# A change to a kernel

A Trainium2 kernel in Tile for eight cores. Each change is traced through the code before it is run; then its result is given, and at the end why.

## The inputs

From the reference program:

~~~python
kernel_name = 'mk_seq_postln_d1_jaxref_r8_f89119'
~~~

The reference program's inputs, by name, type and shape, before any split over the cores:

~~~text
L0_attn_x: bfloat16 [4, 1024, 128]
L0_attn_norm_w: bfloat16 [128]
L0_attn_conv_w: bfloat16 [128, 1, 3]
L0_attn_conv_b: bfloat16 [128]
L0_attn_a: bfloat16 [128]
L0_attn_b: bfloat16 [128]
L0_attn_mlp_norm_w: bfloat16 [128]
L0_attn_w_gate: bfloat16 [128, 512]
L0_attn_b_gate: bfloat16 [512]
L0_attn_w_up: bfloat16 [128, 512]
L0_attn_b_up: bfloat16 [512]
L0_attn_w_down: bfloat16 [512, 128]
L0_attn_b_down: bfloat16 [128]
L0_ffn_gate_w: bfloat16 [64, 128]
L0_ffn_gate_bias: bfloat16 [64]
L0_ffn_Wg: bfloat16 [64, 88, 128]
L0_ffn_Wu: bfloat16 [64, 88, 128]
L0_ffn_Wd: bfloat16 [64, 128, 88]
L0_ffn_Sg: bfloat16 [176, 128]
L0_ffn_Su: bfloat16 [176, 128]
L0_ffn_Sd: bfloat16 [128, 176]
~~~

## The kernel

This version passes the check below.

~~~python
from concourse import mybir
import concourse.bass as bass
from concourse.masks import make_identity
BF = mybir.dt.bfloat16
F32 = mybir.dt.float32
F16 = mybir.dt.float16
F32R = mybir.dt.float32r
A = mybir.AluOpType
AF = mybir.ActivationFunctionType
G = 256
NG = 2
NCH = G // 128
E, I = 64, 88
IH = I // 2
def input_shard_spec():
    return {"L0_attn_x": (("core_a", "core_b"), None, None)}
def kernel(tc, ins, outs):
    nc = tc.nc
    V, S, P, T, SP = nc.vector, nc.scalar, nc.gpsimd, nc.tensor, nc.sync
    i_ = {k.replace("L0_attn_", "").replace("L0_ffn_", ""): v for k, v in ins.items()}
    pid = nc.partition_id(engines=[mybir.EngineType.PE, mybir.EngineType.DVE])
    half = pid % 2
    with (
        tc.sbuf_pool(name="cst", bufs=1) as cp,
        tc.sbuf_pool(name="grp", bufs=2) as gp,
        tc.sbuf_pool(name="mo", bufs=6) as mp,
        tc.psum_pool(name="pa", bufs=2) as pap,
        tc.psum_pool(name="pb", bufs=2) as pbp,
        tc.psum_pool(name="pm", bufs=3) as pmp,
        tc.psum_pool(name="acc", bufs=1) as ap_,
    ):
        def ps(pool, name, shape=(128, 512), dt=F32):
            return pool.tile(list(shape), dt, tag=pool_tag[id(pool)], name=name)
        pool_tag = {id(pap): "pa", id(pbp): "pb", id(pmp): "pm", id(ap_): "acc"}
        xn = cp.tile([128, 1024], BF, name="xn")
        xv = i_["x"][0].rearrange("(c p) d -> p c d", p=128)
        SP.dma_start(out=xn[:, 0:512].rearrange("p (c d) -> p c d", c=4), in_=xv[:, 0:4, :])
        S.dma_start(out=xn[:, 512:1024].rearrange("p (c d) -> p c d", c=4), in_=xv[:, 4:8, :])
        S.preload_act_table(AF.Silu)
        idf = cp.tile([128, 128], F32, name="idf")
        make_identity(nc, idf[:])
        rows = cp.tile([4, 128], BF, name="rows")
        for k, nm in enumerate(["a", "norm_w", "b", "mlp_norm_w"]):
            (S if k == 1 else SP).dma_start(out=rows[k:k + 1, :], in_=i_[nm][:].unsqueeze(0))
        cwt = cp.tile([128, 3], BF, name="cwt")
        P.dma_start(out=cwt[:], in_=i_["conv_w"][:].rearrange("d o k -> d (o k)"))
        w1 = cp.tile([128, 2, 512], BF, name="w1")
        P.dma_start(out=w1[:, 0, :], in_=i_["w_gate"][:])
        P.dma_start(out=w1[:, 1, :], in_=i_["w_up"][:])
        rows2 = cp.tile([8, 128], BF, name="rows2")
        SP.dma_start(out=rows2[0:4, :], in_=i_["b_gate"][:].rearrange("(c p) -> c p", p=128))
        SP.dma_start(out=rows2[4:8, :], in_=i_["b_up"][:].rearrange("(c p) -> c p", p=128))
        cbrow = cp.tile([1, 128], BF, name="cbrow")
        SP.dma_start(out=cbrow[:], in_=i_["conv_b"][:].unsqueeze(0))
        wdn = cp.tile([128, 4, 128], BF, name="wdn")
        SP.dma_start(out=wdn[:], in_=i_["w_down"][:].rearrange("(t p) d -> p t d", p=128))
        bdcol = cp.tile([128, 1], BF, name="bdcol")
        SP.dma_start(out=bdcol[:], in_=i_["b_down"][:].unsqueeze(1))
        WgT = cp.tile([128, E * I], BF, name="WgT")
        WuT = cp.tile([128, E * I], BF, name="WuT")
        SP.dma_start_transpose(out=WgT[:], in_=i_["Wg"][:].flatten_outer_dims())
        SP.dma_start_transpose(out=WuT[:], in_=i_["Wu"][:].flatten_outer_dims())
        WdS = cp.tile([128, 128 * I], BF, name="WdS")
        SP.dma_start(
            out=WdS[:, 0:128 * I - IH],
            in_=bass.AP(tensor=i_["Wd"], offset=0, ap=[[128 * I, E], [IH, 2], [1, 128 * I - IH]]),
        )
        WdV = WdS[:].rearrange("p (h i) -> p h i", i=I)
        mhalf = cp.tile([128, 8], F32, name="mhalf")
        onesf = cp.tile([128, 128], F32, name="onesf")
        onesr = cp.tile([128, 128], F32R, name="onesr")
        oneb = cp.tile([1, G], BF, name="oneb")
        yS = cp.tile([128, 1026], F32R, name="yS")
        U = cp.tile([128, 1024], F32, name="U")
        zc = cp.tile([128, 2], F32, name="zc")
        idr = cp.tile([128, 128], F32R, name="idr")
        idb = cp.tile([128, 128], BF, name="idb")
        idh = cp.tile([128, 128], F16, name="idh")
        cmr = cp.tile([128, 128], F32R, name="cmr")
        ss = cp.tile([128, 8], F32, name="ss")
        v1 = cp.tile([128, 8], F32, name="v1")
        r1 = cp.tile([128, 8], F32, name="r1")
        junk = cp.tile([128, 8, 128], F32, name="junk")
        yn = cp.tile([128, 8, 128], F32R, name="yn")
        cols = cp.tile([128, 4], F32, name="cols")
        scol = cp.tile([128, 1], F32, name="scol")
        bw = cp.tile([128, 1], F32, name="bw")
        ck = cp.tile([128, 3], F32, name="ck")
        dk = cp.tile([128, 3, 128], F32R, name="dk")
        bdf = cp.tile([128, 1], F32, name="bdf")
        nw, w2c = cols[:, 1:2], cols[:, 3:4]
        pows = []
        with tc.manual_schedule(engines={mybir.EngineType.DVE, mybir.EngineType.Pool, mybir.EngineType.Activation, mybir.EngineType.PE}):
            V.memset(mhalf[:], -0.5)
            V.memset(onesf[:], 1.0)
            V.memset(oneb[:], 1.0)
            V.memset(zc[:], 0.0)
            V.tensor_copy(yS[:, 0:1], zc[:, 0:1])
            V.tensor_copy(yS[:, 1025:1026], zc[:, 0:1])
            V.tensor_copy(onesr[:], onesf[:])
            V.tensor_copy(idb[:], idf[:])
            V.tensor_copy(idr[:], idf[:])
            for lo, hi in ((0, 2), (2, 4), (4, 8)):
                for c in range(lo, hi):
                    xc = xn[:, c * 128:(c + 1) * 128]
                    if c % 2:
                        S.activation(junk[:, c, :], xc, AF.Square, accum_out=ss[:, c:c + 1])
                    else:
                        V.scalar_tensor_tensor(junk[:, c, :], xc, 1.0, xc, A.mult, A.mult, accum_out=ss[:, c:c + 1])
                V.tensor_scalar(v1[:, lo:hi], ss[:, lo:hi], 1.0 / 128, 1e-6, A.mult, A.add)
                P.tensor_tensor(r1[:, lo:hi], v1[:, lo:hi], mhalf[:, lo:hi], A.pow)
            cps = ps(pap, "cps", (128, 16), BF)
            T.transpose(cps[:, 0:4], rows[:], idb[0:4, 0:4])
            V.tensor_copy(cols[:], cps[:, 0:4])
            S.activation(scol[:], cols[:, 0:1], AF.Tanh)
            V.tensor_tensor(bw[:], cols[:, 2:3], nw, A.mult)
            V.tensor_scalar(ck[:], cwt[:], nw, None, A.mult)
            yps = [ps(pmp, "yp"), ps(pmp, "yp")]
            def norm_t(c):
                xc = xn[:, c * 128:(c + 1) * 128]
                if c % 2:
                    S.activation(yn[:, c, :], xc, AF.Copy, scale=r1[:, c:c + 1])
                else:
                    V.tensor_scalar(yn[:, c, :], xc, r1[:, c:c + 1], None, A.mult)
            def to_t(c):
                return T.matmul(yps[c // 4][:, (c % 4) * 128:(c % 4 + 1) * 128], lhsT=yn[:, c, :], rhs=idr[:], start=True, stop=True)
            def evac(q):
                o = q * 256
                S.copy(yS[:, 1 + o:1 + o + 256], yps[q // 2][:, o % 512:o % 512 + 256])
            def scan(q):
                o = q * 256
                init = 0.0 if o == 0 else U[:, o - 1:o]
                V.tensor_tensor_scan(U[:, o:o + 256], scol[:].to_broadcast([128, 256]), yS[:, 1 + o:1 + o + 256].bitcast(F32),
                                     init, A.mult, A.add)
            for c in range(4):
                norm_t(c)
                to_t(c)
            evac(0)
            for k in range(3):
                V.tensor_scalar(dk[:, k, :], idf[:], ck[:, k:k + 1], None, A.mult)
            scan(0)
            evac(1)
            XT = ps(pap, "XT")
            for cx in range(4):
                T.matmul(XT[:, cx * 128:(cx + 1) * 128], lhsT=xn[:, bass.ds(half * 512 + cx * 128, 128)], rhs=idb[:], start=True, stop=True)
            for c in range(4, 8):
                norm_t(c)
                yti = to_t(c)
            scan(1)
            evac(2)
            evac(3)
            V.tensor_copy(bdf[:], bdcol[:])
            scan(2)
            V.tensor_scalar(cmr[:], idf[:], 1.0, -1.0 / 128, A.mult, A.add)
            scan(3)
            xTr = cp.tile([128, 512], F32R, name="xTr")
            xti = S.activation(xTr[:], XT[:], AF.Identity, bias=bdf[:])
            pow_last = P.tensor_tensor(v1[:, 0:1], r1[:, 7:8], mhalf[:, 0:1], A.mult)
        with tc.issue_after(pow_last.ins):
            w1r = cp.tile([128, 2, 512], F32R, name="w1r")
            P.tensor_copy(w1r[:, 0, :], w1[:, 0, :])
            P.tensor_copy(w1r[:, 1, :], w1[:, 1, :])
            gwn = cp.tile([64, 128], BF, name="gwn")
            P.dma_start(out=gwn[:], in_=i_["gate_w"][:])
            gb = cp.tile([128, 64], BF, name="gb")
            P.dma_start(out=gb[:], in_=i_["gate_bias"][:].unsqueeze(0).to_broadcast([128, 64]))
            sgu = cp.tile([88, 4, 128], BF, name="sgu")
            P.dma_start(out=sgu[:, 0:2, :], in_=i_["Sg"][:].rearrange("(q p) d -> p q d", p=88))
            P.dma_start(out=sgu[:, 2:4, :], in_=i_["Su"][:].rearrange("(q p) d -> p q d", p=88))
            sdn = cp.tile([128, 176], BF, name="sdn")
            P.dma_start(out=sdn[:], in_=i_["Sd"][:])
            tb = cp.tile([128, 64], F32, name="tb")
            P.iota(tb[:], pattern=[[1, 64]], base=0, channel_multiplier=0, allow_small_or_imprecise_dtypes=True)
            P.tensor_scalar(tb[:], tb[:], -1e-20, 0.0, A.mult, A.add)
            gbh = cp.tile([128, 64], F32, name="gbh")
            P.tensor_scalar(gbh[:], gb[:], 1.0, 0.5, A.mult, A.add)
        cols2 = cp.tile([128, 8], F32, name="cols2")
        wsum = cp.tile([128, 4], F32, name="wsum")
        wjunk = cp.tile([128, 4, 128], BF, name="wjunk")
        wdc = cp.tile([128, 4, 128], F32R, name="wdc")
        gwT = cp.tile([128, 64], F32, name="gwT")
        sguT = cp.tile([128, 4, 88], BF, name="sguT")
        sdT = cp.tile([88, 2, 128], BF, name="sdT")
        PC, PG = (pap, pbp), (pmp, pbp)
        X1, x1, sq, z, C, R2, cc, x2f, xh, wns, RWs = ([None, None] for _ in range(11))
        hs, gus = ([], []), ([], [])
        def wmean(t):
            S.activation(wjunk[:, t, :], wdn[:, t, :], AF.Copy, scale=1.0 / 128, accum_out=wsum[:, t:t + 1])
        def wcenter(t):
            V.tensor_scalar(wdc[:, t, :], wdn[:, t, :], wsum[:, t:t + 1], None, A.subtract)
        def x1_mm(g):
            o = half * 512 + g * G
            X1[g] = ps(PC[g], "X1")
            T.matmul(X1[g][:, 0:G], lhsT=cbrow[:], rhs=oneb[:, 0:G], start=True, stop=False)
            for c in range(NCH):
                T.matmul(X1[g][:, c * 128:(c + 1) * 128], lhsT=xn[:, bass.ds(o + c * 128, 128)], rhs=idb[:], start=False, stop=False)
            for k in range(3):
                T.matmul(X1[g][:, 0:G], lhsT=dk[:, k, :], rhs=yS[:, bass.ds(o + k, G)], start=False, stop=(k == 2))
        def x1_do(g):
            x1[g] = gp.tile([128, G], F32R, name="x1")
            V.scalar_tensor_tensor(x1[g][:], U[:, bass.ds(half * 512 + g * G, G)], bw[:], X1[g][:, 0:G], A.mult, A.add)
            sq[g] = gp.tile([128, G], F32R, name="sq")
            S.activation(sq[g][:], x1[g][:].bitcast(F32), AF.Square)
        def sums(tile_, src):
            for c in range(NCH):
                T.matmul(tile_[:, 256 + 2 * c:258 + 2 * c], lhsT=src[:, c * 128:(c + 1) * 128], rhs=onesr[:, 0:2], start=True, stop=True)
        def rpow(tile_, eps, nm):
            v = gp.tile([128, NCH], F32, name="v" + nm)
            V.tensor_scalar(v[:], tile_[:, 256:256 + 2 * NCH:2], 1.0 / 128, eps, A.mult, A.add)
            r = gp.tile([128, NCH], F32, name="r" + nm)
            P.tensor_tensor(r[:], v[:], mhalf[:, 0:NCH], A.pow)
            return r
        def diag(r, nm):
            dg = gp.tile([128, G], F32R, name="dg" + nm)
            V.tensor_scalar(dg[:, 0:128], idf[:], r[:, 0:1], None, A.mult)
            S.activation(dg[:, 128:256], idf[:], AF.Copy, scale=r[:, 1:2])
            return dg
        def bcast(tile_, dg):
            T.matmul(tile_[:, 0:G], lhsT=onesr[:], rhs=dg[:], start=True, stop=True)
        def z_do(g):
            z[g] = gp.tile([128, G], F32R, name="z")
            V.scalar_tensor_tensor(z[g][:], x1[g][:].bitcast(F32), w2c, X1[g][:, 0:G], A.mult, A.mult)
        def gu_mm(g, t):
            gu = ps(PG[g] if t < 3 else PC[g], "gu")
            T.matmul(gu[:, 0:G], lhsT=w1r[:, 0, t * 128:(t + 1) * 128], rhs=z[g][:], start=True, stop=True)
            T.matmul(gu[:, G:2 * G], lhsT=w1r[:, 1, t * 128:(t + 1) * 128], rhs=z[g][:], start=True, stop=True)
            gus[g].append(gu)
        def h_do(g, t):
            gu = gus[g][t]
            sl = gp.tile([128, G], F32, name="sl", bufs=4)
            S.activation(sl[:], gu[:, 0:G], AF.Silu, bias=cols2[:, t:t + 1])
            h = gp.tile([128, G], F32R, name=f"h{t}")
            V.scalar_tensor_tensor(h[:], gu[:, G:2 * G], cols2[:, 4 + t:5 + t], sl[:], A.add, A.mult)
            hs[g].append(h)
        def c_first(g):
            C[g] = ps(PC[g], "C")
            T.matmul(C[g][:, 0:G], lhsT=cmr[:], rhs=xTr[:, g * G:(g + 1) * G], start=True, stop=False)
            T.matmul(C[g][:, 0:G], lhsT=cmr[:], rhs=x1[g][:], start=False, stop=False)
        def c_h(g, t):
            T.matmul(C[g][:, 0:G], lhsT=wdc[:, t, :], rhs=hs[g][t][:], start=False, stop=(t == 3))
        def sq2_do(g):
            sq[g] = gp.tile([128, G], F32R, name="sq2")
            S.activation(sq[g][:], C[g][:, 0:G], AF.Square)
            cc[g] = gp.tile([128, G], F32, name="cc")
            S.copy(cc[g][:], C[g][:, 0:G])
        def x2_do(g):
            x2f[g] = gp.tile([128, G], F32, name="x2f")
            V.tensor_tensor(x2f[g][:].rearrange("d (c p) -> d p c", c=NCH), cc[g][:].rearrange("d (p c) -> d p c", c=NCH),
                            R2[g][:, 0:G].rearrange("d (p c) -> d p c", c=NCH), A.mult)
            xh[g] = gp.tile([128, G], F16, name="x2h")
            S.copy(xh[g][:], x2f[g][:])
        def router(g):
            LG = ps(PC[g], "LG")
            for c in range(NCH):
                T.matmul(LG[:, c * 64:(c + 1) * 64], lhsT=x2f[g][:, c * 128:(c + 1) * 128], rhs=gwT[:], start=True, stop=True)
            th = gp.tile([128, NCH, 64], F32, name="th")
            S.activation(th[:].rearrange("p c e -> p (c e)"), LG[:, 0:NCH * 64], AF.Tanh, scale=0.5)
            yield "logits"
            ch = gp.tile([128, NCH, 64], F32, name="ch")
            V.scalar_tensor_tensor(ch[:], th[:], 0.5, gbh[:].unsqueeze(1).to_broadcast([128, NCH, 64]), A.mult, A.add)
            sc = gp.tile([128, NCH, 64], F32, name="sc")
            P.tensor_scalar(sc[:], th[:], 0.5, 0.5, A.mult, A.add)
            yield "choice"
            g8 = gp.tile([128, NCH * 8, 8], F32, name="g8")
            for c in range(NCH):
                for q in range(8):
                    V.max(out=g8[:, c * 8 + q, :], in_=ch[:, c, q * 8:(q + 1) * 8])
                    if q % 4 == 3:
                        yield "max"
            gs = gp.tile([128, NCH * 8], F32, name="gs")
            V.tensor_tensor(gs[:], g8[:, :, 0], g8[:, :, 1], A.add)
            yield "gs"
            gt = gp.tile([128, NCH, 8], F32, name="gt")
            gm = gp.tile([128, NCH, 8], F32, name="gm")
            for c in range(NCH):
                V.max(out=gt[:, c, :], in_=gs[:, c * 8:(c + 1) * 8])
            yield "gt"
            for c in range(NCH):
                V.tensor_scalar(gm[:, c, :], gs[:, c * 8:(c + 1) * 8], gt[:, c, 3:4], None, A.is_ge)
            yield "gm"
            mk = gp.tile([128, NCH * 8, 8], F32, name="mk")
            V.tensor_tensor(mk[:], ch[:].rearrange("p c (q e) -> p (c q) e", e=8),
                            gm[:].rearrange("p c q -> p (c q)").unsqueeze(2).to_broadcast([128, NCH * 8, 8]), A.mult)
            mkc = mk[:].rearrange("p (c q) e -> p c (q e)", c=NCH)
            yield "mk"
            P.tensor_tensor(mkc, mkc, tb[:].unsqueeze(1).to_broadcast([128, NCH, 64]), A.add)
            yield "tb"
            t8 = gp.tile([128, NCH, 8], F32, name="t8")
            ww = gp.tile([128, NCH, 64], F32, name="ww")
            wsm = gp.tile([128, NCH], F32, name="wsm")
            for c in range(NCH):
                V.max(out=t8[:, c, :], in_=mkc[:, c, :])
            for c in range(NCH):
                V.scalar_tensor_tensor(ww[:, c, :], mkc[:, c, :], t8[:, c, 7:8], sc[:, c, :], A.is_ge, A.mult,
                                       accum_out=wsm[:, c:c + 1])
            yield "ww"
            V.tensor_scalar(wsm[:], wsm[:], 1e-20, None, A.add)
            yield "wsm"
            wr = gp.tile([128, NCH], F32, name="wr")
            V.reciprocal(wr[:], wsm[:])
            yield "wr"
            wn = gp.tile([128, NCH, 64, 2], BF, name="wn")
            for c in range(NCH):
                V.tensor_scalar(wn[:, c, :, :], ww[:, c, :].unsqueeze(2).to_broadcast([128, 64, 2]), wr[:, c:c + 1], 2.5,
                                A.mult, A.mult)
            wns[g] = wn
            yield "wn"
        warm_tile = ps(ap_, "warm")
        def warm(n):
            for _ in range(n):
                T.matmul(warm_tile[:], lhsT=idb[:], rhs=xn[:, 0:512], start=True, stop=True)
        def router_out(g):
            rw = ps(PC[g], "rw", (128, G), BF)
            for c in range(NCH):
                T.transpose(rw[:, c * 128:(c + 1) * 128], wns[g][:, c, :, :].rearrange("p e q -> p (e q)"), idb[:])
            RW = gp.tile([128, G], BF, name="RW")
            S.copy(RW[:], rw[:])
            RWs[g] = RW
        with tc.manual_schedule(engines={mybir.EngineType.DVE, mybir.EngineType.Activation, mybir.EngineType.PE}):
            x1_mm(0)
            x1_mm(1)
            x1_do(0)
            x1_do(1)
            V.tensor_copy(idh[:], idf[:])
            c2p = ps(pmp, "c2p", (128, 16), BF)
            T.transpose(c2p[:, 0:8], rows2[:], idb[0:8, 0:8])
            V.tensor_copy(cols2[:], c2p[:, 0:8])
            sums(X1[0], sq[0])
            ra = rpow(X1[0], 1e-6, "a")
            sums(X1[1], sq[1])
            rb = rpow(X1[1], 1e-6, "a")
            warm(3)
            wmean(0)
            wmean(1)
            wmean(2)
            dga = diag(ra, "a")
            bcast(X1[0], dga)
            wmean(3)
            wcenter(0)
            gps = ps(pmp, "gps", (128, 64), BF)
            T.transpose(gps[:], gwn[:], idb[0:64, 0:64])
            dgb = diag(rb, "a")
            z_do(0)
            bcast(X1[1], dgb)
            warm(1)
            for t in range(4):
                gu_mm(0, t)
            c_first(0)
            S.copy(gwT[:], gps[:])
            z_do(1)
            for t in range(1, 4):
                wcenter(t)
            for t in range(4):
                h_do(0, t)
            gu_mm(1, 0)
            c_h(0, 0)
            c_h(0, 1)
            gu_mm(1, 1)
            c_h(0, 2)
            c_h(0, 3)
            h_do(1, 0)
            sq2_do(0)
            h_do(1, 1)
            R2[0] = ps(PC[0], "R2")
            sums(R2[0], sq[0])
            ra = rpow(R2[0], 1e-5, "b")
            warm(2)
            gu_mm(1, 2)
            gu_mm(1, 3)
            h_do(1, 2)
            dga = diag(ra, "b")
            c_first(1)
            warm(1)
            c_h(1, 0)
            c_h(1, 1)
            bcast(R2[0], dga)
            h_do(1, 3)
            x2_do(0)
            c_h(1, 2)
            c_h(1, 3)
            warm(2)
            sps = ps(pmp, "sps", (128, 4, 88), BF)
            for q in range(4):
                T.transpose(sps[:, q, :], sgu[:, q, :], idb[0:88, 0:88])
            S.copy(sguT[:], sps[:])
            sq2_do(1)
        everys = [cp.tile([128, 8, NCH * 128], BF, name=f"every{g}") for g in range(NG)]
        out_n = [cp.tile([128, NCH * 128], BF, name=f"out_n{g}") for g in range(NG)]
        NP = 1 + IH // 2
        def up(u):
            g, k = divmod(u, NP)
            x2h, n = xh[g], (128 if k else 88)
            lo = 2 * (k - 1)
            gg, uu = ps(seq[2 * u], "gg"), ps(seq[2 * u + 1], "uu")
            for i in range(2):
                T.matmul(gg[0:n, i * G:(i + 1) * G], lhsT=WgT[:, lo + i::IH] if k else sguT[:, i, :], rhs=x2h[:], start=True, stop=True)
            for i in range(2):
                T.matmul(uu[0:n, i * G:(i + 1) * G], lhsT=WuT[:, lo + i::IH] if k else sguT[:, 2 + i, :], rhs=x2h[:], start=True, stop=True)
            sl = mp.tile([128, 2 * G], BF, name="msl", bufs=8)
            S.activation(sl[0:n, :], gg[0:n, :], AF.Silu)
            src = uu
            if u < 9 or (u % 3 == 1 and u < 2 * NP - 3):
                src = mp.tile([128, 2 * G], BF, name="uc", bufs=8)
                S.copy(src[0:n, :], uu[0:n, :])
            return sl, src
        def m1_do(u, pair):
            n = 128 if u % NP else 88
            m1 = mp.tile([128, 2 * G], BF, name="m1", bufs=14)
            V.tensor_tensor(m1[0:n, :], pair[0][0:n, :], pair[1][0:n, :], A.mult)
            return m1
        m2s = {}
        def scale(u, m1):
            m2 = mp.tile([128, 2 * G], BF, name="m2", bufs=10)
            (P if u % 5 not in (1, 3) and u < 2 * NP - 3 else V).tensor_tensor(
                m2[:].rearrange("p (i t) -> p i t", i=2), m1[:].rearrange("p (i t) -> p i t", i=2),
                RWs[u // NP][:].unsqueeze(1).to_broadcast([128, 2, G]), A.mult)
            m2s[u] = m2
            return m2
        accs = {}
        def down(u, m2):
            g, k = divmod(u, NP)
            n, lo = (128 if k else 88), 2 * (k - 1)
            m2 = m2s.get(u, m2)
            if k == 0:
                accs[g] = ps(ap_, "acc", (128, NCH, 128)) if g == 0 else ps(pap, "accB", (128, NCH, 128))
                for c in range(NCH):
                    T.matmul(accs[g][:, c, :], lhsT=xh[g][:, c * 128:(c + 1) * 128], rhs=idh[:], start=(c == 0), stop=False, skip_group_check=True)
            for i in range(2):
                for c in range(NCH):
                    T.matmul(accs[g][:, c, :], lhsT=m2[0:n, i * G + c * 128:i * G + (c + 1) * 128],
                             rhs=WdV[:, :, lo + i] if k else sdT[:, i, :], start=False, stop=(k == NP - 1 and i == 1), skip_group_check=True)
            if k == NP - 1:
                finish(g)
        def finish(g):
            acc = accs[g]
            st = gp.tile([128, NCH, 6], F32, name="st")
            mv = gp.tile([128, NCH, 2], F32, name="mv")
            for c in range(NCH):
                V.bn_stats(st[:, c, :], acc[:, c, :])
                V.bn_aggr(mv[:, c, :], st[:, c, :])
            vo = gp.tile([128, NCH], F32, name="vo")
            V.tensor_scalar(vo[:], mv[:, :, 1], 1e-5, None, A.add)
            ro = gp.tile([128, NCH], F32, name="ro")
            P.tensor_tensor(ro[:], vo[:], mhalf[:, 0:NCH], A.pow)
            for c in range(NCH):
                V.tensor_scalar(out_n[g][:, c * 128:(c + 1) * 128], acc[:, c, :], mv[:, c, 0:1], ro[:, c:c + 1], A.subtract, A.mult)
        nA = 2 * NP
        seq = ([pmp] * 8 + [pmp, pmp, pmp, pap, pap] * 20)[:nA] + [pmp, pmp, pmp, pbp, pbp] * 20
        pend = []
        lag = 8
        def emit(u):
            return [u, m1_do(u, up(u))]
        pairs, first = {}, 9
        with tc.manual_schedule(engines={mybir.EngineType.PE, mybir.EngineType.DVE}):
            def until(r, name):
                for at in r:
                    if at == name:
                        return
            rA, rB = router(0), router(1)
            until(rA, "logits")
            sps2 = ps(pmp, "sps2", (88, 2, 128), BF)
            for q in range(2):
                T.transpose(sps2[:, q, :], sdn[:, q * 88:(q + 1) * 88], idb[:])
            S.copy(sdT[:], sps2[:])
            warm(2)
            pairs[0] = up(0)
            R2[1] = ps(PC[1], "R2")
            sums(R2[1], sq[1])
            until(rA, "choice")
            until(rA, "max")
            until(rA, "max")
            rb = rpow(R2[1], 1e-5, "b")
            until(rA, "max")
            until(rA, "max")
            pairs[1] = up(1)
            dgb = diag(rb, "b")
            bcast(R2[1], dgb)
            until(rA, "gs")
            pend.append([0, m1_do(0, pairs[0])])
            until(rA, "gt")
            until(rA, "gm")
            x2_do(1)
            until(rA, "mk")
            until(rA, "tb")
            pairs[2] = up(2)
            pend.append([1, m1_do(1, pairs[1])])
            until(rB, "logits")
            pairs[3] = up(3)
            until(rA, "ww")
            until(rB, "choice")
            until(rA, "wsm")
            until(rB, "max")
            until(rA, "wr")
            until(rB, "max")
            until(rA, "wn")
            pairs[4] = up(4)
            router_out(0)
            until(rB, "max")
            until(rB, "max")
            pend.append([2, m1_do(2, pairs[2])])
            scale(*pend[1])
            until(rB, "gs")
            pairs[5] = up(5)
            pend.append([3, m1_do(3, pairs[3])])
            scale(*pend[2])
            until(rB, "gt")
            scale(*pend[3])
            until(rB, "gm")
            pend.append([4, m1_do(4, pairs[4])])
            until(rB, "mk")
            until(rB, "tb")
            scale(*pend[4])
            pairs[6] = up(6)
            down(*pend.pop(0))
            pend.append([5, m1_do(5, pairs[5])])
            scale(*pend[-1])
            until(rB, "ww")
            pairs[7] = up(7)
            down(*pend.pop(0))
            until(rB, "wsm")
            pend.append([6, m1_do(6, pairs[6])])
            scale(*pend[-1])
            until(rB, "wr")
            until(rB, "wn")
            pend.append([7, m1_do(7, pairs[7])])
            scale(*pend[-1])
            pairs[8] = up(8)
            down(*pend.pop(0))
            router_out(1)
            pend.append([8, m1_do(8, pairs[8])])
            scale(*pend[-1])
        lag = 5
        with tc.manual_schedule(engines={mybir.EngineType.PE}):
            for u in range(first, 2 * NP):
                m1 = m1_do(u, up(u))
                if u % NP:
                    scale(u, m1)
                pend.append([u, m1])
                if u == 13:
                    for g in range(NG):
                        P.tensor_copy(everys[g][:, 0, 0:1], RWs[1][:, 0:1])
                if u == 20:
                    lag = 4
                while len(pend) > lag:
                    down(*pend.pop(0))
            while pend:
                down(*pend.pop(0))
        ov = outs[0][:].rearrange("b t d -> (b t) d").rearrange("(r g p c) d -> g p r (c d)", r=8, g=NG, c=NCH)
        with tc.collective(replica_groups=[list(range(8))], shared_outs=[e[:] for e in everys], sems=NG) as cc_:
            for g in range(NG):
                cc_.remote_dma_broadcast_einops(everys[g][:], out_n[g][:], remote_sem=cc_.sems[g], repeat="R p f -> S p R f")
                cc_.wait_inc(cc_.sems[g], 16, acquire=[everys[g][:]])
                SP.dma_start(out=ov[g], in_=everys[g][:])
~~~

## The check

Each version is built for the chip and then run in the instruction-level simulator with its race detector on. The run must end, and the outputs must be finite and agree with the reference within bounds. A version can fail by a data race, a semaphore race, a deadlock, NaN or inf, wrong values, a read of memory that it has not written, or a refusal by the build. The simulator fills memory that was never written with NaN and refuses most reads of bytes that still belong to an earlier tile. Tile gives a tile its slot at its first write; tiles of one tag take their slots in the order in which the code first writes them, while other ready work may be reordered; a deadlock over slots is found when the kernel is built.

## Change 1, to the kernel above

~~~diff
--- before.py
+++ after.py
@@ -329,7 +329,15 @@
             ra = rpow(X1[0], 1e-6, "a")
             sums(X1[1], sq[1])
             rb = rpow(X1[1], 1e-6, "a")
-            warm(3)
+            warm(1)
+            gps = ps(pmp, "gps", (128, 64), BF)
+            T.transpose(gps[:], gwn[:], idb[0:64, 0:64])
+            sps = ps(pmp, "sps", (128, 4, 88), BF)
+            for q in range(4):
+                T.transpose(sps[:, q, :], sgu[:, q, :], idb[0:88, 0:88])
+            sps2 = ps(pmp, "sps2", (88, 2, 128), BF)
+            for q in range(2):
+                T.transpose(sps2[:, q, :], sdn[:, q * 88:(q + 1) * 88], idb[:])
             wmean(0)
             wmean(1)
             wmean(2)
@@ -337,16 +345,16 @@
             bcast(X1[0], dga)
             wmean(3)
             wcenter(0)
-            gps = ps(pmp, "gps", (128, 64), BF)
-            T.transpose(gps[:], gwn[:], idb[0:64, 0:64])
             dgb = diag(rb, "a")
+            S.copy(gwT[:], gps[:])
+            S.copy(sguT[:], sps[:])
+            S.copy(sdT[:], sps2[:])
             z_do(0)
             bcast(X1[1], dgb)
             warm(1)
             for t in range(4):
                 gu_mm(0, t)
             c_first(0)
-            S.copy(gwT[:], gps[:])
             z_do(1)
             for t in range(1, 4):
                 wcenter(t)
@@ -379,10 +387,6 @@
             c_h(1, 2)
             c_h(1, 3)
             warm(2)
-            sps = ps(pmp, "sps", (128, 4, 88), BF)
-            for q in range(4):
-                T.transpose(sps[:, q, :], sgu[:, q, :], idb[0:88, 0:88])
-            S.copy(sguT[:], sps[:])
             sq2_do(1)
         everys = [cp.tile([128, 8, NCH * 128], BF, name=f"every{g}") for g in range(NG)]
         out_n = [cp.tile([128, NCH * 128], BF, name=f"out_n{g}") for g in range(NG)]
@@ -399,7 +403,7 @@
             sl = mp.tile([128, 2 * G], BF, name="msl", bufs=8)
             S.activation(sl[0:n, :], gg[0:n, :], AF.Silu)
             src = uu
-            if u < 9 or (u % 3 == 1 and u < 2 * NP - 3):
+            if u < 13 or (u % 3 == 1 and u < 2 * NP - 3):
                 src = mp.tile([128, 2 * G], BF, name="uc", bufs=8)
                 S.copy(src[0:n, :], uu[0:n, :])
             return sl, src
@@ -457,91 +461,95 @@
                     if at == name:
                         return
             rA, rB = router(0), router(1)
+            def m1s(*us):
+                for u in us:
+                    pend.append([u, m1_do(u, pairs[u])])
+            def sc_(*us):
+                for u in us:
+                    scale(u, dict(map(tuple, pend))[u])
             until(rA, "logits")
-            sps2 = ps(pmp, "sps2", (88, 2, 128), BF)
-            for q in range(2):
-                T.transpose(sps2[:, q, :], sdn[:, q * 88:(q + 1) * 88], idb[:])
-            S.copy(sdT[:], sps2[:])
-            warm(2)
+            warm(1)
             pairs[0] = up(0)
+            until(rA, "wn")
             R2[1] = ps(PC[1], "R2")
             sums(R2[1], sq[1])
-            until(rA, "choice")
-            until(rA, "max")
-            until(rA, "max")
+            pairs[1] = up(1)
             rb = rpow(R2[1], 1e-5, "b")
-            until(rA, "max")
-            until(rA, "max")
-            pairs[1] = up(1)
-            dgb = diag(rb, "b")
-            bcast(R2[1], dgb)
-            until(rA, "gs")
-            pend.append([0, m1_do(0, pairs[0])])
-            until(rA, "gt")
-            until(rA, "gm")
-            x2_do(1)
-            until(rA, "mk")
-            until(rA, "tb")
             pairs[2] = up(2)
-            pend.append([1, m1_do(1, pairs[1])])
-            until(rB, "logits")
             pairs[3] = up(3)
-            until(rA, "ww")
-            until(rB, "choice")
-            until(rA, "wsm")
-            until(rB, "max")
-            until(rA, "wr")
-            until(rB, "max")
-            until(rA, "wn")
+            m1s(0, 1)
             pairs[4] = up(4)
             router_out(0)
+            dgb = diag(rb, "b")
+            m1s(2)
+            sc_(1)
+            pairs[5] = up(5)
+            bcast(R2[1], dgb)
+            down(*pend.pop(0))
+            m1s(3)
+            sc_(2, 3)
+            x2_do(1)
+            m1s(4)
+            pairs[6] = up(6)
+            down(*pend.pop(0))
+            sc_(4)
+            m1s(5)
+            until(rB, "logits")
+            sc_(5)
+            pairs[7] = up(7)
+            m1s(6)
+            down(*pend.pop(0))
+            sc_(6)
+            until(rB, "choice")
+            m1s(7)
             until(rB, "max")
+            pairs[8] = up(8)
+            sc_(7)
             until(rB, "max")
-            pend.append([2, m1_do(2, pairs[2])])
-            scale(*pend[1])
+            down(*pend.pop(0))
+            m1s(8)
+            until(rB, "max")
+            sc_(8)
+            until(rB, "max")
+            pairs[9] = up(9)
             until(rB, "gs")
-            pairs[5] = up(5)
-            pend.append([3, m1_do(3, pairs[3])])
-            scale(*pend[2])
+            m1s(9)
+            down(*pend.pop(0))
             until(rB, "gt")
-            scale(*pend[3])
+            sc_(9)
             until(rB, "gm")
-            pend.append([4, m1_do(4, pairs[4])])
+            pairs[10] = up(10)
+            m1s(10)
             until(rB, "mk")
             until(rB, "tb")
-            scale(*pend[4])
-            pairs[6] = up(6)
-            down(*pend.pop(0))
-            pend.append([5, m1_do(5, pairs[5])])
-            scale(*pend[-1])
+            sc_(10)
+            pairs[11] = up(11)
+            down(*pend.pop(0))
+            m1s(11)
             until(rB, "ww")
-            pairs[7] = up(7)
-            down(*pend.pop(0))
+            sc_(11)
             until(rB, "wsm")
-            pend.append([6, m1_do(6, pairs[6])])
-            scale(*pend[-1])
+            pairs[12] = up(12)
+            m1s(12)
             until(rB, "wr")
+            sc_(12)
             until(rB, "wn")
-            pend.append([7, m1_do(7, pairs[7])])
-            scale(*pend[-1])
-            pairs[8] = up(8)
-            down(*pend.pop(0))
+            down(*pend.pop(0))
+            pairs[13] = up(13)
+            m1s(13)
+            sc_(13)
             router_out(1)
-            pend.append([8, m1_do(8, pairs[8])])
-            scale(*pend[-1])
-        lag = 5
+            first = 14
         with tc.manual_schedule(engines={mybir.EngineType.PE}):
             for u in range(first, 2 * NP):
                 m1 = m1_do(u, up(u))
                 if u % NP:
                     scale(u, m1)
                 pend.append([u, m1])
-                if u == 13:
+                if u == first:
                     for g in range(NG):
                         P.tensor_copy(everys[g][:, 0, 0:1], RWs[1][:, 0:1])
-                if u == 20:
-                    lag = 4
-                while len(pend) > lag:
+                while len(pend) > 6:
                     down(*pend.pop(0))
             while pend:
                 down(*pend.pop(0))
~~~

### Trace

1. Hunks in order.
 - `warm(3)` becomes `warm(1)`, then `gps`, `sps`, `sps2` (tag pm) are written by PE transposes of `gwn`, `sgu`, `sdn`.
 - The old `gps` site goes; `S.copy` into `gwT`, `sguT`, `sdT` now follows `diag(rb, "a")`; the late `gwT` copy goes.
 - The late `sps` block goes.
 - The `uu` copy condition becomes `u < 13`.
 - The third block is rewritten: helpers `m1s`, `sc_`; router A runs through before `R2[1]`; units up to 13 are interleaved by hand; `first = 14`.
 - The last loop uses `len(pend) > 6`, and the `everys` touch moves to `u == first`.

2. Do pm's three slots rotate without a cycle? First-write order: yp, yp, c2p, gps, sps, sps2, gu(0,0), gu(0,1), gu(0,2), gg0, uu0. Slots: yp0 s0, yp1 s1, c2p s2, gps s0, sps s1, sps2 s2, gu00 s0, gu01 s1, gu02 s2. gps and sps need the `evac` calls of block 1. sps2 needs c2p read by `V.tensor_copy(cols2[:], c2p[:, 0:8])`, which stands on DVE before `rpow` and needs only the transpose of `rows2`. That edge is satisfied early.

3. gu00, gu01 and gu02 need the three S copies. Activation is hand-ordered here: squares, wmean 0-2, half of dga, wmean 3, half of dgb, three copies, then the Silus. What could hold the copies? dgb needs `rb`, a Pool pow on a DVE value from `sums(X1[1], sq[1])`, which PE issues before the transposes. The copies otherwise need only transposes that precede `bcast(X1[0], dga)`. No item before the copies on S waits for gu_mm, so no loop exists through PE and S.

4. Could PE stall for ever on `sgu` or `sdn`? Both are loaded by `P.dma_start` under `issue_after(pow_last.ins)`, and `pow_last` is in block 1. None of those Pool instructions reads a result of block 2. PE waits for the data at worst.

5. Who writes the weight tiles before use? `gwT` is first read in `router`, `sguT` in `up(0)`, `sdT` in `down(0)`; all three copies stand in block 2. Shapes agree: `sps` is 128 x 4 x 88 with all four slices written; `sps2` is 88 x 2 x 128 with both slices written. At 704 and 512 bytes per partition they fit one 2 KiB bank. Copies PSUM to SBUF on ScalarE are legal.

6. pa and pb. pa order: X1[0], gu03, C0, R2[0], LG0, rw0, uu5, gg6, then gg8, uu8. `seq` gives units 0-4 pm,pm; unit 5 pm,pa; unit 6 pa,pm; unit 7 pm,pm; unit 8 pa,pa; unit 13 pa,pa. rw0 needs R2[0] or an equivalent slot free, read by `x2_do(0)` in block 2; uu5 needs LG0 read by the tanh. gg6 needs rw0 read by `S.copy(RW[:], rw[:])`. pb order: gu13, C1, R2[1], LG1, rw1. LG1 needs C1, read by `sq2_do(1)`; rw1 needs R2[1], read by `x2_do(1)`. All of these readers precede.

7. Does PE wait for DVE through an `up` tile? For units 0-12 `u < 13` holds, and for 13, 13 % 3 = 1 holds, so both gg and uu are read only by Activation. Activation is not hand-ordered in block 3. msl and uc have 8 slots, and at most three units (2, 3, 4 at `up(4)`) are ahead of their m1. So no PSUM release in this block hangs on a later DVE line.

8. First trips. `until(rA, "logits")` writes LG0, then `up(0)`, and `until(rA, "wn")` runs every router A step on DVE. These need the tanh, Pool's sc and tb, and nothing PE issues later. `sums(R2[1], sq[1])`, up(1), `rpow`: the DVE value waits for a PE line already placed. m1s(0, 1), up(4), router_out(0) sets `RWs[0]`; then dgb, m1s(2), sc_(1). With 1 % 5 = 1 the scale is on DVE, waiting for RW, whose transposes sit after up(4) on PE. PE there needs only wn and S reads. It proceeds.

9. `bcast(R2[1], dgb)` is after up(5) on PE; dgb on DVE is before sc_(1). `down(0)` follows with its unscaled m1 through `m2s.get(u, m2)`; the acc slot held `warm`, last written by `warm(1)` in this block, before. `x2_do(1)` waits for bcast, already issued. Would router B read an unwritten x2f[1]? `until(rB, "logits")` stands after `x2_do(1)`, and `rB` does not run before its first `until`. Closed by that line.

10. Is each `sc_` lookup present, and each popped unit scaled? After down(0) pend is [1, 2]; m1s(3) and sc_(2, 3) find both; down(1) after sc_(1); pend [2, 3, 4] at sc_(4); down(2) after sc_(2); down(3) after sc_(3); down(4), down(5), down(6) after theirs. sc_(8) sees [4..8]. sc_(13) sees [7..13]. Each pair exists: up(12) precedes m1s(12), up(13) precedes m1s(13). No down comes before its unit's `sc_`.

11. Router B's yields: choice, four max (2 chunks x 2), gs, gt, gm, mk, tb, ww, wsm, wr, wn; the new text calls `until` for four max steps and for each other name in that order. `wns[1]` is set before the "wn" yield, and router_out(1) comes after it.

12. Slots of mp at the border: m2 has 10, units 7-13 hold 7, and unit 14 makes 8; then pops of 7 and 8 bring pend to 6. A middle trip, u = 23: `u % NP` is 0, no scale, k = 0 at its down. m1 has 14 slots; m1(14) needs one that is free again, and unit 0's is freed by down(0). Last trip u = 45 gives 7 entries, pops to 6, then drains 40-45. down(23) writes accB in pa, whose last `seq` uses are indices 41 and 42, long read by then.

13. The `everys` touch at u = 14 reads `RWs[1]`, set by router_out(1) in block 3. `lag` is no longer read by the loop. Accumulation in acc starts only at c = 0; the Trainium skill's PSUM page says a `first_mm` clears the bank's bits, and no other group shares that bank while acc lives.

14. Weighing: the riskiest new access is the reuse of pm slots by gu(0,0..2) over the transposes, closed by S copies that precede any Silu and wait on nothing later. The reordering of router B after `x2_do(1)` also closes. No fault was found; the forecast is a pass.

Verdict before the run: it passes the check (chance of passing: 88 in 100).

### Result

The version passed the check.

## Why change 1 passed

A near version deadlocked:

~~~text
concourse.bass_interp.DeadlockException: Deadlock detected!
Tile sps_348 (needed by I-349, InstMatmult from kernel.py::352) is waiting for a slot of tag 'acc' of pool 'acc' (bufs=1); all of that tag's slots are held by warm_270.
If the tiles on a line above must be live at the same time, raise bufs= for their tag or give some of them another tag.
Core 0, ins I-350, InstMatmult from kernel.py::352 deadlocked waiting for instruction I-349, InstMatmult from kernel.py::352 to start in instruction I-350
Core 0, ins I-351, InstMatmult from kernel.py::352 deadlocked waiting for instruction I-350, InstMatmult from kernel.py::352 to start in instruction I-351
[cut]
~~~

From that version to this one:

~~~diff
--- before.py
+++ after.py
@@ -330,5 +330,13 @@
             sums(X1[1], sq[1])
             rb = rpow(X1[1], 1e-6, "a")
-            warm(3)
+            warm(1)
+            gps = ps(pmp, "gps", (128, 64), BF)
+            T.transpose(gps[:], gwn[:], idb[0:64, 0:64])
+            sps = ps(pmp, "sps", (128, 4, 88), BF)
+            for q in range(4):
+                T.transpose(sps[:, q, :], sgu[:, q, :], idb[0:88, 0:88])
+            sps2 = ps(pmp, "sps2", (88, 2, 128), BF)
+            for q in range(2):
+                T.transpose(sps2[:, q, :], sdn[:, q * 88:(q + 1) * 88], idb[:])
             wmean(0)
             wmean(1)
@@ -338,7 +346,8 @@
             wmean(3)
             wcenter(0)
-            gps = ps(pmp, "gps", (128, 64), BF)
-            T.transpose(gps[:], gwn[:], idb[0:64, 0:64])
             dgb = diag(rb, "a")
+            S.copy(gwT[:], gps[:])
+            S.copy(sguT[:], sps[:])
+            S.copy(sdT[:], sps2[:])
             z_do(0)
             bcast(X1[1], dgb)
@@ -347,13 +356,4 @@
                 gu_mm(0, t)
             c_first(0)
-            S.copy(gwT[:], gps[:])
-            sps = ps(ap_, "sps", (128, 4, 88), BF)
-            for q in range(4):
-                T.transpose(sps[:, q, :], sgu[:, q, :], idb[0:88, 0:88])
-            S.copy(sguT[:], sps[:])
-            sps2 = ps(ap_, "sps2", (88, 2, 128), BF)
-            for q in range(2):
-                T.transpose(sps2[:, q, :], sdn[:, q * 88:(q + 1) * 88], idb[:])
-            S.copy(sdT[:], sps2[:])
             z_do(1)
             for t in range(1, 4):
~~~

The place most open to breaking is where the `sgu` and `sdn` transposes take their PSUM slots. In the near version they were `ps(ap_, "sps", ...)` and `ps(ap_, "sps2", ...)`, placed after `c_first(0)`. Pool `acc` has `bufs=1`, and `warm_tile = ps(ap_, "warm")` held its only slot. More `warm` matmuls on that same tile stood later in hand-ordered PE code. The slot could be released only after the last of them, and they stood behind the transposes on PE. The message says this: `sps_348` waits for a slot of tag 'acc', "all of that tag's slots are held by warm_270", and PE instructions queue behind I-349.

The passing version takes `ps(pmp, "sps", ...)` and `ps(pmp, "sps2", ...)`. Tag pm has three slots, last held by yp, yp and c2p. Their readers, `evac` and `V.tensor_copy(cols2[:], c2p[:, 0:8])`, wait for nothing that PE issues later. The three `S.copy` lines into `gwT`, `sguT` and `sdT` stand before the first Silu, so the slots return to the first three `gu_mm` tiles. In tag acc, `down(0)` writes acc only after the last `warm(1)`. The rule over slots comes from the message; the order of the code shows the cycle is absent.

On a chip. No chip run of this version is shown, and a pass in the simulator leaves that open.

The trace in hindsight. The forecast was right. Steps 2 and 3 decided it, closing the pm rotation; step 9 closed the acc slot that the near version blocked. Step 7 is false in "at most three units (2, 3, 4 at `up(4)`) are ahead of their m1": at `up(3)` four units (0, 1, 2, 3) stand ahead of their m1, since `m1s(0, 1)` is written after it. The 8 slots still suffice, because each unit's m1 is written before the `up` that takes its slots again, eight units later. Step 12's count of pa's last `seq` uses is right: `nA` is 46, and counting from 8 in fives, pap falls last at 41 and 42, with pm at 43 to 45. The result settles the doubts over slots and unscaled units.

To carry over. When transposes move between PSUM tags in hand-ordered PE code, check that each slot's holder has its last use before the new tile's first write on that engine, and that the readers freeing it wait on nothing later.
